# A change to a kernel

A Trainium2 kernel in raw Bass. Each change is traced through the code before it is run; then its result is given, and at the end why.

## The inputs

From the reference program:

~~~python
kernel_name = 'mk_sandwich_d1_jaxref_r8_614a85'
_drawn_inputs = setup_inputs
def setup_inputs(seed: int=0):
    np.random.seed(seed)
    _w = jnp.asarray
    def _L0_attn_setup():
        import jax, jax.numpy as jnp
        import numpy as np
        DIM = 128
        key = jax.random.key(seed)
        kx, kw = jax.random.split(key)
        x = jax.random.normal(kx, (4, 256, DIM), dtype=jnp.float32)
        W_qkv = jax.random.normal(kw, (3 * DIM, DIM), dtype=jnp.float32) * DIM ** (-0.5)
        return {'x': x, 'W_qkv': W_qkv}
    _L0_attn_in = _L0_attn_setup()
    def _L0_ffn_setup():
        import jax, jax.numpy as jnp
        import numpy as np
        D_IN, D_HID = (128, 512)
        def _ternary(key, shape):
            return jax.random.randint(key, shape, -1, 2).astype(jnp.float32)
        def _tlin(x, w, s):
            return jnp.einsum('bsi,oi->bso', x, w) * s
        key = jax.random.key(seed)
        ks = jax.random.split(key, 12)
        inv = lambda fan: 1.0 / np.sqrt(fan).astype(np.float32)
        return {'x': jax.random.normal(ks[0], (4, 256, D_IN), dtype=jnp.float32), 'w1_w': _ternary(ks[1], (D_HID, D_IN)), 'w1_s': jax.random.uniform(ks[2], (D_HID,), dtype=jnp.float32) * inv(D_IN), 'w2_w': _ternary(ks[3], (D_HID, D_IN)), 'w2_s': jax.random.uniform(ks[4], (D_HID,), dtype=jnp.float32) * inv(D_IN), 'h1_w': _ternary(ks[5], (D_HID, D_HID)), 'h1_s': jax.random.uniform(ks[6], (D_HID,), dtype=jnp.float32) * inv(D_HID), 'h2_w': _ternary(ks[7], (D_HID, D_HID)), 'h2_s': jax.random.uniform(ks[8], (D_HID,), dtype=jnp.float32) * inv(D_HID), 'w3_w': _ternary(ks[9], (D_IN, D_HID)), 'w3_s': jax.random.uniform(ks[10], (D_IN,), dtype=jnp.float32) * inv(D_HID)}
    _L0_ffn_in = _L0_ffn_setup()
    _d = {'L0_attn_x': _L0_attn_in['x'], 'L0_attn_W_qkv': _L0_attn_in['W_qkv'], 'L0_ffn_w1_w': _L0_ffn_in['w1_w'], 'L0_ffn_w1_s': _L0_ffn_in['w1_s'], 'L0_ffn_w2_w': _L0_ffn_in['w2_w'], 'L0_ffn_w2_s': _L0_ffn_in['w2_s'], 'L0_ffn_h1_w': _L0_ffn_in['h1_w'], 'L0_ffn_h1_s': _L0_ffn_in['h1_s'], 'L0_ffn_h2_w': _L0_ffn_in['h2_w'], 'L0_ffn_h2_s': _L0_ffn_in['h2_s'], 'L0_ffn_w3_w': _L0_ffn_in['w3_w'], 'L0_ffn_w3_s': _L0_ffn_in['w3_s']}
    _x0 = _d['L0_attn_x']
    _d['L0_attn_x'] = jax.random.normal(jax.random.fold_in(jax.random.key(seed), 1), (8, 256, 128), dtype=_x0.dtype)
    del _x0
    return _d
def setup_inputs(seed=0):
    import zlib
    import numpy as np
    out = dict(_drawn_inputs(seed))
    spreads = {}
    factors = {}
    for name, (base, spread) in spreads.items():
        noise = np.random.default_rng([zlib.crc32(name.encode()), seed]).standard_normal(out[name].shape)
        drawn = base * np.exp(spread * noise) if base else spread * noise
        out[name] = jnp.asarray(drawn.astype(out[name].dtype))
    for name, factor in factors.items():
        out[name] = (out[name] * factor).astype(out[name].dtype)
    return out
~~~

## The kernel

This version passes the check below. Parts that the changes do not touch are left out, as marked.

~~~python
from contextlib import ExitStack
import numpy as np
import concourse.bass as bass
from concourse import mybir
P = 128
BATCHES, SEQ, D = 8, 256, 128
HID = 512
TILES = BATCHES * SEQ // P
KT = HID // P
EPS = 1e-5
SCALE = float(D) ** -0.5
SIZES = (2, 4, 4, 4, 2)
BLOCKS = len(SIZES)
LAST = BLOCKS - 1
TB = max(SIZES)
TOK = TB * P
T0 = [sum(SIZES[:b]) for b in range(BLOCKS + 1)]
G0 = [t // 2 for t in T0]
def width(b):
    return SIZES[b] * P
def tiles(b):
    return slice(T0[b], T0[b + 1])
# ... lines 23 to 25 left out
N_SCALES = 4 * KT + 1
def sandwich_kernel(nc, x, w_attn, w12, h1, h2, w3, scales, out):
    f32, f32r = mybir.dt.float32, mybir.dt.float32r
    ACT, ALU = mybir.ActivationFunctionType, mybir.AluOpType
    AX = mybir.AxisListType.X
    x_view = x.rearrange("g (p j) d -> p g (j d)", j=2)
    out_view = out.rearrange("g (p j) d -> p g (j d)", j=2)
    ctx = ExitStack()
    with ctx:
        def sb(name, shape, dt=f32):
            return ctx.enter_context(nc.sbuf_tensor(name, shape, dt))
        def bank(name):
            return ctx.enter_context(nc.psum_tensor(name, [P, 512], f32))
        def sem(name):
            return ctx.enter_context(nc.semaphore(name))
# ... lines 41 to 54 left out
        low_bits = sb("low_bits", [P, 2 * HID], mybir.dt.bfloat16)
        low_pairs = sb("low_pairs", [P, HID], mybir.dt.bfloat16)
        low_sums = sb("low_sums", [P, 6])
        ones_sq, w3_diag, w3_row = sb("ones_sq", [P, P]), sb("w3_diag", [P, D]), sb("w3_row", [P, D])
        w3_scaled = sb("w3_scaled", [P, KT * D])
        flags = sb("flags", [1, 2])
        LOW_PARTS = ((0, 3), (3, 6))
        xs = sb("xs", [P, TILES, D])
        x1 = sb("x1", [P, TILES, D])
        outs = sb("outs", [P, TILES, D])
        xn2 = sb("xn2", [P, TB, D])
        y_n = sb("y_n", [P, TB, D])
        stats = sb("stats", [P, 4, TILES, 6])
# ... lines 68 to 76 left out
        LN_X, LN_O, LN_X1, LN_Y = range(4)
        x2T_hi, x2T_lo = sb("x2T_hi", [P, TOK], f32r), sb("x2T_lo", [P, TOK], f32r)
        silu1 = sb("silu1", [P, 2, TOK])
        act_full = sb("act_full", [P, KT, TOK])
        a_hi = [sb(f"a{n}_hi", [P, KT, TOK], f32r) for n in (1, 2, 3)]
        a_lo = [sb(f"a{n}_lo", [P, KT, TOK], f32r) for n in (1, 2, 3)]
        yT = sb("yT", [P, TOK])
        F = [bank(f"F{i}") for i in range(4)]
        A = [bank(f"A{i}") for i in range(4)]
# ... lines 86 to 94 left out
        borrowed, odd, even = Lane(), attention_buffers("odd"), attention_buffers("even")
# ... lines 96 to 98 left out
        borrowed.v, borrowed.pT = act_full[:, 1, half:TOK], act_full[:, 3:4, :]
        def up_banks(b, o):
            if b < LAST:
                return F[2 * (o % 2)], F[2 * (o % 2) + 1]
            return ((A[0], A[1]), (A[3], A[2]))[o % 2]
        def gated(b):
            return act_full if b < LAST else odd.pT[:, :, :].rearrange("p g (h t) -> p (g h) t", h=2)
        def full_of(n, b):
            return gated(b) if n == 0 else act_full
        class Banks:
            def __init__(self, xT, gT, v, scores, pT, o, x2T):
                self.xT, self.gT, self.v, self.scores, self.pT, self.o, self.x2T = xT, gT, v, scores, pT, o, x2T
        first_banks = Banks(F[0], F[1], F[2], (F[3],), (F[0],), F[1], F[3])
# ... lines 112 to 138 left out
        o_in_psum, x1_ready, xn2_ready = sem("o_in_psum"), sem("x1_ready"), sem("xn2_ready")
        x2T_in_psum, x2T_hi_ready, x2T_ready = sem("x2T_in_psum"), sem("x2T_hi_ready"), sem("x2T_ready")
        up_in_psum, silu_ready = sem("up_in_psum"), sem("silu_ready")
        h1_in_psum, h2_in_psum, yT_in_psum = sem("h1_in_psum"), sem("h2_in_psum"), sem("yT_in_psum")
        a_full = [sem(f"a{n}_full") for n in (1, 2, 3)]
        a_hi_ready = [sem(f"a{n}_hi_ready") for n in (1, 2, 3)]
        a_lo_pool = [sem(f"a{n}_lo_pool") for n in (1, 2, 3)]
        a_lo_dve = [sem(f"a{n}_lo_dve") for n in (1, 2, 3)]
        yT_ready, y_in_psum = sem("yT_ready"), sem("y_in_psum")
        y_shift_ready, yn_ready, out_ready, last_ready, out_stored = (
            sem("y_shift_ready"), sem("yn_ready"), sem("out_ready"), sem("last_ready"), sem("out_stored"))
        POOL_LO = ((0, 0, 0, 0, 0), (0, 0, 0, 0, 0), (0, 0, 0, 0, 0))
        A1, A2, A3 = range(3)
        def lo_done(n, b, o):
            on_pool = POOL_LO[n]
            if o < on_pool[b]:
                return a_lo_pool[n], sum(on_pool[:b]) + o + 1
            return a_lo_dve[n], KT * b - sum(on_pool[:b]) + o - on_pool[b] + 1
        LOW_ON_DVE = (0, 0, 0, 0, 0, 0)
        def low_half(n):
            if n < 1:
                raw, loaded = w12_raw[:, :], w12_loaded
            elif n < 3:
                raw, loaded = h1_raw[:, 2 * n - 2:2 * n, :].rearrange("p k o -> p (k o)"), h1_loaded
            elif n < 5:
                raw, loaded = h2_raw[:, 2 * n - 6:2 * n - 4, :].rearrange("p k o -> p (k o)"), h2_loaded
            else:
                raw, loaded = w3_raw[:, :], w3_loaded
            return raw.bitcast(mybir.dt.uint16).rearrange("p (n h) -> p n h", h=2)[:, :, 0], loaded
        XT, GT, V, PT = range(4)
        BY_DVE = ((0, 0, 0, 0, 0), (0, 0, 0, 0, 0), (0, 0, 0, 0, 0), (0, 0, 0, 0, 0, 0, 0, 0))
        BY = ((xT_by_act, xT_by_dve), (gT_by_act, gT_by_dve), (v_by_act, v_by_dve), (pT_by_act, pT_by_dve))
        def copied(kind, n):
            e = BY_DVE[kind][n]
            return BY[kind][e], sum(other == e for other in BY_DVE[kind][0:n + 1])
        def wait_copied(engine, kind, n):
            engine.wait_ge(*copied(kind, n))
        def xT_free(engine, b):
            if b > 2:
                engine.wait_ge(scores_ready, G0[b - 1])
                engine.wait_ge(v_in_psum, b - 1)
        def gT_free(engine, b):
            if b > 2:
                engine.wait_ge(scores_ready, G0[b - 1])
        def attended(engine, b):
            if b > 2:
                engine.wait_ge(o_in_psum, G0[b - 1])
        def last_bank(t):
            return (A[2], A[1], A[3], A[0])[t]
        def a_used(n, b):
            return ((h1_in_psum, KT * b), (h2_in_psum, KT * b), (yT_in_psum, b))[n]
        block = ctx.enter_context(nc.Block())
        @block.sync
        def _(sp):
            def load_x(b):
                sp.dma_start(xs[:, tiles(b), :].rearrange("p (g j) d -> p g (j d)", j=2),
                             x_view[:, G0[b]:G0[b + 1], :]).then_inc(x_loaded[b], 16)
            def store(b):
                sp.wait_ge(out_ready, b + 1)
                sp.dma_start(out_view[:, G0[b]:G0[b + 1], :],
                             outs[:, tiles(b), :].rearrange("p (g j) d -> p g (j d)", j=2)).then_inc(out_stored, 16)
            def store_last(t):
                g, j = G0[LAST] + t // 2, t % 2
                sp.wait_ge(last_ready, t + 1)
                sp.dma_start(out_view[:, g, j * D:(j + 1) * D], outs[:, T0[LAST] + t, :]).then_inc(out_stored, 16)
            load_x(0)
            sp.dma_start(wa_raw[:, :], w_attn).then_inc(wa_loaded, 16)
            load_x(1)
            sp.dma_start(sc[:, :], scales).then_inc(sc_loaded, 16)
            load_x(2)
            sp.dma_start(w12_raw[:, :], w12).then_inc(w12_loaded, 16)
            sp.dma_start(h1_raw[:, :, :], h1.rearrange("(k p) o -> p k o", p=P)).then_inc(h1_loaded, 16)
            sp.dma_start(h2_raw[:, :, :], h2.rearrange("(k p) o -> p k o", p=P)).then_inc(h2_loaded, 16)
            load_x(3)
            sp.dma_start(w3_raw[:, :], w3).then_inc(w3_loaded, 16)
            load_x(4)
            store(0)
            store(1)
            store(2)
            store(3)
            store_last(0)
            store_last(1)
            sp.wait_ge(out_stored, 16 * (LAST + SIZES[LAST]))
        @block.gpsimd
        def _(pool):
            nc.gpsimd.memset(warm[:, :], 0.0).then_inc(warm_ready, 1)
            nc.gpsimd.memset(ident[:, :], 0.0).then_inc(zeroed, 1)
            nc.gpsimd.memset(minus_half[:, :], -0.5).then_inc(zeroed, 1)
            nc.gpsimd.memset(ones[:, :], 1.0).then_inc(zeroed, 1)
            nc.gpsimd.memset(ones_sq[:, :], 1.0).then_inc(zeroed, 1)
            pool.wait_ge(zeroed, 4)
            nc.gpsimd.affine_select(out=ident[:, :], in_=ident[:, :], compare_op=ALU.not_equal, fill=1.0, base=0,
                                    pattern=[[-1, P]], channel_multiplier=1).then_inc(ident_ready, 1)
# ... lines 232 to 237 left out
            def round_w3():
                nc.gpsimd.dma_start(w3_hi[:, :], w3).then_inc(w3_rounded, 16)
            def rsqrt(ln, b):
                pool.wait_ge(var_ready[ln], b + 1)
                nc.gpsimd.tensor_tensor(rstd[:, ln, tiles(b)], ve[:, ln, tiles(b)], minus_half[:, 0:SIZES[b]],
                                        ALU.pow).then_inc(rstd_ready[ln], 1)
            def rsqrt_last(t):
                n = T0[LAST] + t
                pool.wait_ge(var_ready[LN_Y], LAST + t + 1)
                nc.gpsimd.tensor_tensor(rstd[:, LN_Y, n:n + 1], ve[:, LN_Y, n:n + 1], minus_half[:, 0:1],
                                        ALU.pow).then_inc(rstd_ready[LN_Y], 1)
            def lo_part(n, b, o):
                c = slice(0, width(b))
                pool.wait_ge(a_hi_ready[n], KT * b + o + 1)
                pool.wait_ge(a_full[n], KT * b + o + 1)
                nc.gpsimd.tensor_tensor(a_lo[n][:, o, c], full_of(n, b)[:, o, c], a_hi[n][:, o, c].bitcast(f32),
                                        ALU.subtract).then_inc(a_lo_pool[n], 1)
            def last_add(b):
                pool.wait_ge(yn_ready, T0[b + 1])
                pool.wait_ge(x1_ready, b + 1)
                nc.gpsimd.tensor_tensor(outs[:, tiles(b), :], y_n[:, 0:SIZES[b], :], x1[:, tiles(b), :], ALU.add).then_inc(out_ready, 1)
            rsqrt(LN_X, 0)
            round_w12()
# ... lines 261 to 277 left out
            rsqrt(LN_X1, 3)
            rsqrt(LN_X, 4)
            rsqrt(LN_Y, 2)
            last_add(2)
            rsqrt(LN_O, 4)
            rsqrt(LN_X1, 4)
            rsqrt(LN_Y, 3)
            last_add(3)
            rsqrt_last(0)
            rsqrt_last(1)
        @block.scalar
        def _(act):
            def hi_from_psum(dst, src, ready, n, done):
                act.wait_ge(ready, n)
                nc.scalar.activation(dst, src, ACT.Copy).then_inc(done, 1)
            def exps(b, g):
                act.wait_ge(max_ready, G0[b] + g + 1)
                if b > 2:
                    act.wait_ge(pT_in_psum, G0[b - 1])
                for j in range(2):
                    t = T0[b] + 2 * g + j
                    nc.scalar.activation(lane(b).probs[:, 2 * g + j, :], banks(b).scores[g][:, j * SEQ:(j + 1) * SEQ], ACT.Exp,
                                         bias=neg_max[:, t:t + 1], accum_out=sums[:, t:t + 1]).then_inc(probs_ready, 1)
            def xT_copy(b):
                c = slice(0, width(b))
                xT_free(act, b)
                hi_from_psum(lane(b).xT[:, c], banks(b).xT[:, c], xT_in_psum, b + 1, xT_by_act)
            def gT_copy(b):
                c = slice(0, width(b))
                gT_free(act, b)
                hi_from_psum(lane(b).gT[:, c], banks(b).gT[:, c], gT_in_psum, b + 1, gT_by_act)
            def v_copy(b):
                c = slice(0, width(b))
                attended(act, b)
                hi_from_psum(lane(b).v[:, c], banks(b).v[:, c], v_in_psum, b + 1, v_by_act)
            def pT_copy(b, g):
                attended(act, b)
                hi_from_psum(lane(b).pT[:, g, :], banks(b).pT[g][:, :], pT_in_psum, G0[b] + g + 1, pT_by_act)
            def x2T_high(b):
                c = slice(0, width(b))
                if b > 0:
                    act.wait_ge(up_in_psum, KT * b)
                hi_from_psum(x2T_hi[:, c], banks(b).x2T[:, c], x2T_in_psum, b + 1, x2T_hi_ready)
            def silu(b, o):
                c = slice(0, width(b))
                act.wait_ge(up_in_psum, KT * b + o + 1)
                if KT * b + o >= 2:
                    act.wait_ge(a_full[A1], KT * b + o - 1)
                if b == 0 and o == 0:
                    act.wait_ge(sc_loaded, 16)
                nc.scalar.activation(silu1[:, o % 2, c], up_banks(b, o)[0][:, c], ACT.Silu,
                                     scale=sc[:, S_W1 + o:S_W1 + o + 1]).then_inc(silu_ready, 1)
            def gelu(n, b, o):
                c = slice(0, width(b))
                s = (S_H1, S_H2)[n - 1] + o
                act.wait_ge((h1_in_psum, h2_in_psum)[n - 1], KT * b + o + 1)
                if n == A2 and b == LAST:
                    act.wait_ge(*lo_done(A3, b - 1, o))
                else:
                    act.wait_ge(*lo_done(n - 1, b, o))
                nc.scalar.activation(act_full[:, o, c], F[o][:, c], ACT.Gelu, scale=sc[:, s:s + 1]).then_inc(a_full[n], 1)
            def gelu_high(n, b, o):
                c = slice(0, width(b))
                s = (S_H1, S_H2)[n - 1] + o
                act.wait_ge((h1_in_psum, h2_in_psum)[n - 1], KT * b + o + 1)
                if b > 0:
                    act.wait_ge(*a_used(n, b))
                nc.scalar.activation(a_hi[n][:, o, c], F[o][:, c], ACT.Gelu, scale=sc[:, s:s + 1]).then_inc(a_hi_ready[n], 1)
            def scaled_yT(b):
                c = slice(0, width(b))
                act.wait_ge(yT_in_psum, b + 1)
                if b > 0:
                    act.wait_ge(y_in_psum, b)
                nc.scalar.activation(yT[:, c], A[2][:, c], ACT.Copy, scale=sc[:, S_W3:S_W3 + 1]).then_inc(yT_ready, 1)
            def y_normalised(b):
                act.wait_ge(y_shift_ready, b + 1)
                if b > 0:
                    act.wait_ge(out_ready, b)
                for t in range(SIZES[b]):
                    n = T0[b] + t
                    nc.scalar.activation(y_n[:, t, :], A[2][:, t * D:(t + 1) * D], ACT.Identity,
                                         bias=y_shift[:, n:n + 1], scale=rstd[:, LN_Y, n:n + 1]).then_inc(yn_ready, 1)
            def low_sum(n):
                half_words, loaded = low_half(n)
                act.wait_ge(loaded, 16)
                before = sum(not dve_has for dve_has in LOW_ON_DVE[0:n])
                if before > 0:
                    act.wait_ge(low_by_act, before)
                columns = KT * D if n == 5 else 2 * HID
                nc.scalar.activation(low_bits[:, 0:columns], half_words, ACT.Copy,
                                     accum_out=low_sums[:, n:n + 1]).then_inc(low_by_act, 1)
            def qk_copy():
                act.wait_ge(qk_summed, 1)
                nc.scalar.activation(qk[:, :], F[3][:, 0:D], ACT.Copy, scale=SCALE).then_inc(qk_ready, 1)
            qk_copy()
            xT_copy(0)
# ... lines 374 to 381 left out
            xT_copy(2)
            low_sum(1)
            low_sum(2)
            gT_copy(2)
            v_copy(2)
            exps(1, 0)
            exps(1, 1)
            exps(2, 0)
            x2T_high(0)
            pT_copy(1, 0)
            pT_copy(1, 1)
            exps(2, 1)
            silu(0, 0)
            silu(0, 1)
            silu(0, 2)
            silu(0, 3)
            low_sum(3)
# ... lines 399 to 485 left out
            gelu_high(A2, 3, 1)
            gelu(A2, 3, 1)
            gelu_high(A2, 3, 2)
            gelu(A2, 3, 2)
            gelu_high(A2, 3, 3)
            gelu(A2, 3, 3)
            gelu_high(A3, 3, 0)
            gelu(A3, 3, 0)
            gelu_high(A3, 3, 1)
            gelu(A3, 3, 1)
            gelu_high(A3, 3, 2)
            gelu(A3, 3, 2)
            gelu_high(A3, 3, 3)
            gelu(A3, 3, 3)
            x2T_high(4)
            silu(4, 0)
            silu(4, 1)
            silu(4, 2)
            silu(4, 3)
            scaled_yT(3)
            y_normalised(3)
            gelu_high(A2, 4, 0)
            gelu(A2, 4, 0)
            gelu_high(A2, 4, 1)
            gelu(A2, 4, 1)
            gelu_high(A2, 4, 2)
            gelu(A2, 4, 2)
            gelu_high(A2, 4, 3)
            gelu(A2, 4, 3)
            gelu(A3, 4, 0)
            gelu(A3, 4, 1)
            gelu(A3, 4, 2)
            gelu(A3, 4, 3)
        @block.vector
        def _(dve):
            links = [0]
            def link(ins):
                links[0] += 1
                ins.then_inc(chain, 1)
                dve.wait_ge(chain, links[0])
            def lo_from(dst, full, hi, hi_sem, n, done):
                dve.wait_ge(hi_sem, n)
                nc.vector.tensor_tensor(dst, full, hi.bitcast(f32), ALU.subtract).then_inc(done, 1)
# ... lines 529 to 537 left out
            def normalise(b, ln, src, dst, done):
                dve.wait_ge(rstd_ready[ln], b + 1)
                for t in range(SIZES[b]):
                    n = T0[b] + t
                    nc.vector.tensor_scalar(dst[:, t, :], src[:, n, :], mv[:, ln, n, 0:1], rstd[:, ln, n:n + 1],
                                            ALU.subtract, ALU.mult).then_inc(done, 1)
            def x_statistics(b):
                dve.wait_ge(x_loaded[b], 16)
                statistics(b, LN_X, lambda t: xs[:, T0[b] + t, :])
                variance(b, LN_X)
            def x_normalised(b):
                if b > 2:
                    dve.wait_ge(xT_in_psum, b - 1)
                normalise(b, LN_X, xs, lane(b).xn, xn_ready)
# ... lines 552 to 558 left out
            def gT_copy(b):
                c = slice(0, width(b))
                gT_free(dve, b)
                copy_from_psum(lane(b).gT[:, c], banks(b).gT[:, c], gT_in_psum, b + 1, gT_by_dve)
            def v_copy(b):
                c = slice(0, width(b))
                attended(dve, b)
                copy_from_psum(lane(b).v[:, c], banks(b).v[:, c], v_in_psum, b + 1, v_by_dve)
            def pT_copy(b, g):
                attended(dve, b)
                copy_from_psum(lane(b).pT[:, g, :], banks(b).pT[g][:, :], pT_in_psum, G0[b] + g + 1, pT_by_dve)
            def maxima(b, g):
                t = T0[b] + 2 * g
                dve.wait_ge(scores_ready, G0[b] + g + 1)
                nc.vector.tensor_reduce(neg_max[:, t:t + 2], banks(b).scores[g][:, :].rearrange("p (j m) -> p j m", j=2),
                                        AX, ALU.max, negate=True).then_inc(max_ready, 1)
# ... lines 575 to 578 left out
            def attention_out(b):
                dve.wait_ge(o_in_psum, G0[b + 1])
                statistics(b, LN_O, lambda t: banks(b).o[:, t * D:(t + 1) * D])
                dve.wait_ge(sums_ready, b + 1)
                nc.vector.tensor_tensor(ve[:, LN_O, tiles(b)], mv[:, LN_O, tiles(b), 1], eps_s2[:, tiles(b)], ALU.add).then_inc(var_ready[LN_O], 1)
            def x1_block(b):
                dve.wait_ge(rstd_ready[LN_O], b + 1)
                for t in range(SIZES[b]):
                    n = T0[b] + t
                    last = nc.vector.scalar_tensor_tensor(x1[:, n, :], banks(b).o[:, t * D:(t + 1) * D], rstd[:, LN_O, n:n + 1],
                                                          xs[:, n, :], ALU.mult, ALU.add)
                last.then_inc(x1_ready, 1)
                nc.vector.tensor_tensor(o_shift[:, tiles(b)], mv[:, LN_O, tiles(b), 0], rstd[:, LN_O, tiles(b)], ALU.mult)
                dve.wait_ge(x1_ready, b + 1)
                statistics(b, LN_X1, lambda t: x1[:, T0[b] + t, :])
                variance(b, LN_X1)
            def x1_normalised(b):
                if b > 0:
                    dve.wait_ge(x2T_in_psum, b)
                normalise(b, LN_X1, x1, xn2, xn2_ready)
            def x2T_low(b):
                c = slice(0, width(b))
                lo_from(x2T_lo[:, c], banks(b).x2T[:, c], x2T_hi[:, c], x2T_hi_ready, b + 1, x2T_ready)
            def gate(b, o):
                c = slice(0, width(b))
                dve.wait_ge(silu_ready, KT * b + o + 1)
                if b == LAST:
                    attended(dve, LAST + 1)
                elif b > 0:
                    dve.wait_ge(*lo_done(A3, b - 1, o))
                nc.vector.scalar_tensor_tensor(gated(b)[:, o, c], up_banks(b, o)[1][:, c], sc[:, S_W2 + o:S_W2 + o + 1],
                                               silu1[:, o % 2, c], ALU.mult, ALU.mult).then_inc(a_full[A1], 1)
            def high(n, b, o):
                c = slice(0, width(b))
                if b > 0 and o == 0:
                    dve.wait_ge(*a_used(n, b))
                dve.wait_ge(a_full[n], KT * b + o + 1)
                nc.vector.tensor_copy(a_hi[n][:, o, c], full_of(n, b)[:, o, c]).then_inc(a_hi_ready[n], 1)
            def low(n, b, o):
                c = slice(0, width(b))
                dve.wait_ge(a_full[n], KT * b + o + 1)
                lo_from(a_lo[n][:, o, c], full_of(n, b)[:, o, c], a_hi[n][:, o, c], a_hi_ready[n], KT * b + o + 1, a_lo_dve[n])
            def y_statistics(b):
                dve.wait_ge(y_in_psum, b + 1)
                statistics(b, LN_Y, lambda t: A[2][:, t * D:(t + 1) * D])
                variance(b, LN_Y)
            def y_shifts(b):
                dve.wait_ge(rstd_ready[LN_Y], b + 1)
                link(nc.vector.tensor_tensor(y_scaled[:, tiles(b)], mv[:, LN_Y, tiles(b), 0], rstd[:, LN_Y, tiles(b)], ALU.mult))
                nc.vector.scalar_tensor_tensor(y_shift[:, tiles(b)], y_scaled[:, tiles(b)], -1.0, o_shift[:, tiles(b)],
                                               ALU.mult, ALU.subtract).then_inc(y_shift_ready, 1)
            def shift_x1(b):
                for t in range(T0[b], T0[b + 1]):
                    nc.vector.tensor_scalar(x1[:, t, :], x1[:, t, :], o_shift[:, t:t + 1], None, ALU.subtract).then_inc(x1_shifted, 1)
# ... lines 633 to 637 left out
            def last_statistics(t):
                n = T0[LAST] + t
                dve.wait_ge(y_in_psum, LAST + t + 1)
                link(nc.vector.bn_stats(stats[:, LN_Y, n, :], last_bank(t)[:, 0:D]))
                link(nc.vector.bn_aggr(mv[:, LN_Y, n, :], stats[:, LN_Y, n, :]))
                nc.vector.tensor_scalar(ve[:, LN_Y, n:n + 1], mv[:, LN_Y, n, 1:2], EPS, None, ALU.add).then_inc(var_ready[LN_Y], 1)
            def last_centred(t):
                n = T0[LAST] + t
                nc.vector.tensor_scalar(outs[:, n, :], last_bank(t)[:, 0:D], mv[:, LN_Y, n, 0:1], None, ALU.subtract).then_inc(y_centred, 1)
# ... lines 647 to 680 left out
            squared_sums(0)
            x_statistics(2)
            x_normalised(2)
            attention_out(0)
            x1_block(0)
            maxima(1, 0)
            maxima(1, 1)
            maxima(2, 0)
            maxima(2, 1)
            x1_normalised(0)
            x2T_low(0)
            copy_flags(0)
            squared_sums(1)
# ... lines 694 to 795 left out
            low(A2, 3, 0)
            low(A2, 3, 1)
            low(A2, 3, 2)
            low(A2, 3, 3)
            attention_out(4)
            x1_block(4)
            low(A3, 3, 0)
            low(A3, 3, 1)
            low(A3, 3, 2)
            low(A3, 3, 3)
            x1_normalised(4)
            x2T_low(4)
            gate(4, 0)
            high(A1, 4, 0)
            low(A1, 4, 0)
            gate(4, 1)
            high(A1, 4, 1)
            low(A1, 4, 1)
            gate(4, 2)
            high(A1, 4, 2)
            low(A1, 4, 2)
            gate(4, 3)
            high(A1, 4, 3)
            low(A1, 4, 3)
            y_statistics(3)
            y_shifts(3)
            shift_x1(4)
            low(A2, 4, 0)
            low(A2, 4, 1)
            low(A2, 4, 2)
            low(A2, 4, 3)
            last_statistics(0)
            last_statistics(1)
            last_centred(0)
            last_centred(1)
            last_out(0)
            last_out(1)
        @block.tensor
        def _(pe):
            flag = {}
            def sum_flags(group):
                if group == 0:
                    pe.wait_ge(x1_ready, 1)
                else:
                    wait_copied(pe, PT, G0[2] - 1)
                parts = range(*LOW_PARTS[group])
                on_dve = sum(LOW_ON_DVE[0:parts[-1] + 1])
                if on_dve > 0:
                    pe.wait_ge(low_by_dve, on_dve)
                if on_dve < parts[-1] + 1:
                    pe.wait_ge(low_by_act, parts[-1] + 1 - on_dve)
                nc.tensor.matmul((F[1], A[1])[group][0:1, 0:len(parts)], ones[:, :], low_sums[:, parts[0]:parts[-1] + 1],
                                 start=True, stop=True).then_inc(flags_in_psum, 1)
            def read_flag(group):
                pe.wait_ge(flags_ready, group + 1)
                flag[group] = pe.value_load(flags[0:1, group:group + 1].bitcast(mybir.dt.int32))
            def x_transposes(b):
                if b == 2:
                    wait_copied(pe, V, 0)
                elif b > 2:
                    if SIZES[b - 1] == 4:
                        wait_copied(pe, PT, G0[b] - 1)
                    if b == 3:
                        pe.wait_ge(flags_ready, 2)
                    else:
                        wait_copied(pe, GT, b - 1)
                for t in range(SIZES[b]):
                    pe.wait_ge(xn_ready, T0[b] + t + 1)
                    last = nc.tensor.transpose(banks(b).xT[:, t * P:(t + 1) * P], lane(b).xn[:, t, :], ident[:, :])
                last.then_inc(xT_in_psum, 1)
            def g_projection(b):
                c = slice(0, width(b))
                wait_copied(pe, XT, b)
                if b == 0:
                    pe.wait_ge(qk_ready, 1)
                nc.tensor.matmul(banks(b).gT[:, c], qk[:, :], lane(b).xT[:, c], start=True, stop=True).then_inc(gT_in_psum, 1)
            def v_projection(b):
                wait_copied(pe, XT, b)
                if b == 0:
                    pe.wait_ge(wa_loaded, 16)
                if b > 1:
                    wait_copied(pe, V, b - 1)
                if b > 2:
                    pe.wait_ge(yn_ready, T0[b - 2])
                for t in range(SIZES[b]):
                    c = slice(t * P, (t + 1) * P)
                    last = nc.tensor.matmul(banks(b).v[:, c], lane(b).xT[:, c], wv, start=True, stop=True)
                last.then_inc(v_in_psum, 1)
            def scores(b, g):
                wait_copied(pe, GT, b)
                if b == 1 and g == 0:
                    pe.wait_ge(w3_row_ready, 1)
                elif b == 2:
                    if g == 0:
                        wait_copied(pe, V, 2)
                    else:
                        pe.wait_ge(probs_ready, T0[2] + 2)
                elif b > 2:
                    pe.wait_ge((x2T_ready, x1_ready)[g], b)
                keys = slice(g * SEQ, (g + 1) * SEQ)
                for j in range(2):
                    c = slice((2 * g + j) * P, (2 * g + j + 1) * P)
                    last = nc.tensor.matmul(banks(b).scores[g][:, j * SEQ:(j + 1) * SEQ], lane(b).gT[:, c], lane(b).xT[:, keys],
                                            start=True, stop=True)
                last.then_inc(scores_ready, 1)
            def probs_transposes(b, g):
                bank = banks(b).pT[g]
                pe.wait_ge(probs_ready, T0[b] + 2 * g + 2)
                if b == 0:
                    wait_copied(pe, XT, 0)
                elif b == 2:
                    pe.wait_ge(*((x2T_ready, b), (flags_ready, 2))[g])
                elif g == 1:
                    wait_copied(pe, GT, b)
                for h in range(2):
                    for j in range(2):
                        c = (2 * h + j) * P
                        last = nc.tensor.transpose(bank[:, c:c + P], lane(b).probs[:, 2 * g + j, h * P:(h + 1) * P], ident[:, :])
                last.then_inc(pT_in_psum, 1)
            def attend(b, g):
                wait_copied(pe, PT, G0[b] + g)
                wait_copied(pe, V, b)
                if b == 0:
                    wait_copied(pe, GT, 0)
                elif g == 0:
                    if SIZES[b] == 4 and b != 2:
                        pe.wait_ge(probs_ready, T0[b + 1])
                    elif b > 1:
                        pe.wait_ge(x1_ready, b)
                for j in range(2):
                    c = slice((2 * g + j) * D, (2 * g + j + 1) * D)
                    for h in range(2):
                        last = nc.tensor.matmul(banks(b).o[:, c], lane(b).pT[:, g, (2 * h + j) * P:(2 * h + j + 1) * P],
                                                lane(b).v[:, (2 * g + h) * D:(2 * g + h + 1) * D], start=(h == 0), stop=(h == 1))
                last.then_inc(o_in_psum, 1)
            def x2_transposes(b):
                for t in range(SIZES[b]):
                    pe.wait_ge(xn2_ready, T0[b] + t + 1)
                    last = nc.tensor.transpose(banks(b).x2T[:, t * P:(t + 1) * P], xn2[:, t, :], ident[:, :])
                last.then_inc(x2T_in_psum, 1)
            def slow_branch(n, groups, lo_again):
                with pe.If(flag[n] != 0):
                    for out, terms in groups:
                        for k, (_, w_raw, x_hi, _) in enumerate(terms):
                            nc.tensor.matmul(out, w_raw, x_hi.bitcast(f32), start=(k == 0), stop=False, skip_group_check=True)
                        for k, (w_hi, _, _, x_lo) in enumerate(terms[:lo_again]):
                            nc.tensor.matmul(out, w_hi, x_lo, start=False, stop=False, skip_group_check=True)
# ... lines 943 to 976 left out
            def bank_free(n, b, slices):
                if n == A1:
                    for o in slices:
                        if b == LAST:
                            pe.wait_ge(a_full[A3], KT * (b - 1) + o + 1)
                        else:
                            pe.wait_ge(a_full[A1], KT * b + 3 + o // 2)
                elif n == A2:
                    for o in slices:
                        pe.wait_ge(a_full[A2], KT * b + o + 1)
                else:
                    wait_copied(pe, V, min(b + 2, BLOCKS - 1))
                    if b == 0 and SIZES[2] == 4:
                        pe.wait_ge(probs_ready, T0[3])
                    if b > 0:
                        pe.wait_ge(yn_ready, T0[b])
                    if b == LAST - 1:
                        pe.wait_ge(a_full[A1], KT * LAST + KT)
            def high_terms(n, b, groups, ks):
                for k in ks:
                    pe.wait_ge(a_hi_ready[n], KT * b + k + 1)
                    if b == 0 and k == 0:
                        pe.wait_ge((h1_rounded, h2_rounded, w3_rounded)[n], 16)
                    for out, terms in groups:
                        nc.tensor.matmul(out, terms[k][0], terms[k][2], start=(k == 0), stop=False)
            def low_terms(n, b, groups, ks):
                last = []
                for k in ks:
                    pe.wait_ge(*lo_done(n, b, k))
                    last = [nc.tensor.matmul(out, terms[k][0], terms[k][3], start=False, stop=(k == KT - 1)) for out, terms in groups]
                return last
            def begin(n, b, slices, early):
                groups = groups_of(n, b, slices)
                bank_free(n, b, slices)
                high_terms(n, b, groups, range(early))
                low_terms(n, b, groups, range(early))
            def end(n, b, slices, early):
                groups = groups_of(n, b, slices)
                if early == 0:
                    bank_free(n, b, slices)
                high_terms(n, b, groups, range(early, KT))
                slow_branch((0, 1, 1)[n], groups, early)
                for last in low_terms(n, b, groups, range(early, KT)):
                    last.then_inc((h1_in_psum, h2_in_psum, yT_in_psum)[n], 1)
            def last_down(t, k):
                pe.wait_ge(a_full[A3], KT * LAST + k + 1)
                if k == 0 and t == 0:
                    pe.wait_ge(w3_scaled_ready, 1)
                    pe.wait_ge(yn_ready, T0[LAST])
                elif k == 0:
                    wait_copied(pe, GT, LAST)
                    if SIZES[LAST - 1] == 4:
                        wait_copied(pe, PT, G0[LAST] - 1)
                last = nc.tensor.matmul(last_bank(t)[:, 0:D], act_full[:, k, t * P:(t + 1) * P], w3_scaled[:, k * D:(k + 1) * D],
                                        start=(k == 0), stop=(k == KT - 1))
                if k == KT - 1:
                    last.then_inc(y_in_psum, 1)
            def w3_broadcast():
                pe.wait_ge(w3_diag_ready, 1)
                nc.tensor.matmul(A[3][:, 0:D], ones_sq[:, :], w3_diag[:, :], start=True, stop=True).then_inc(w3_row_in_psum, 1)
            def y_transposes(b):
                pe.wait_ge(yT_ready, b + 1)
                for t in range(SIZES[b]):
                    last = nc.tensor.transpose(A[2][:, t * P:(t + 1) * P], yT[:, t * P:(t + 1) * P], ident[:, :])
                last.then_inc(y_in_psum, 1)
# ... lines 1042 to 1057 left out
            probs_transposes(0, 0)
            g_projection(1)
            v_projection(1)
            x_transposes(2)
            attend(0, 0)
            scores(1, 0)
            scores(1, 1)
            g_projection(2)
            v_projection(2)
            scores(2, 0)
            scores(2, 1)
            x2_transposes(0)
            sum_flags(0)
            read_flag(0)
            probs_transposes(1, 0)
            probs_transposes(1, 1)
            up(0, 0)
            up(0, 1)
            up(0, 2)
            up(0, 3)
            sum_flags(1)
            read_flag(1)
            attend(1, 0)
            attend(1, 1)
            begin(A1, 0, (0, 1), 3)
            end(A1, 0, (0, 1), 3)
            end(A1, 0, (2,), 0)
            end(A1, 0, (3,), 0)
            begin(A2, 0, (0, 1), 3)
            end(A2, 0, (0, 1), 3)
# ... lines 1088 to 1146 left out
            probs_transposes(4, 0)
            begin(A1, 3, (0, 1), 3)
            end(A1, 3, (0, 1), 3)
            end(A1, 3, (2,), 0)
            end(A1, 3, (3,), 0)
            attend(4, 0)
            begin(A2, 3, (0, 1), 3)
            end(A2, 3, (0, 1), 3)
            end(A2, 3, (2,), 0)
            end(A2, 3, (3,), 0)
            x2_transposes(4)
            up(4, 0)
            up(4, 1)
            up(4, 2)
            up(4, 3)
            begin(A3, 3, (0,), 3)
            end(A3, 3, (0,), 3)
            y_transposes(3)
            begin(A1, 4, (0, 1), 3)
            end(A1, 4, (0, 1), 3)
            end(A1, 4, (2,), 0)
            end(A1, 4, (3,), 0)
            begin(A2, 4, (0, 1), 3)
            end(A2, 4, (0, 1), 3)
            end(A2, 4, (2,), 0)
            end(A2, 4, (3,), 0)
            last_down(0, 0)
            last_down(0, 1)
            last_down(0, 2)
            last_down(0, 3)
            last_down(1, 0)
            last_down(1, 1)
            last_down(1, 2)
            last_down(1, 3)
def kernel(**inputs):
# ... lines 1182 to 1196 left out
    args = [nc.dram_tensor(name, v.shape, mybir.dt.from_np(v.dtype), kind="ExternalInput").ap() for name, v in arrays.items()]
    out = nc.dram_tensor("out", (BATCHES, SEQ, D), mybir.dt.float32, kind="ExternalOutput").ap()
# ... lines 1199 to 1202 left out
~~~

## The check

Each version is built for the chip and then run in the instruction-level simulator with its race detector on. The run must end, and the outputs must be finite and agree with the reference within bounds. A version can fail by a data race, a semaphore race, a deadlock, NaN or inf, wrong values, a read of memory that it has not written, or a refusal by the build. The simulator fills memory that was never written with NaN and refuses most reads of bytes that still belong to an earlier tile.

## Change 1, to the kernel above

~~~diff
--- before.py
+++ after.py
@@ -9,7 +9,7 @@
 KT = HID // P
 EPS = 1e-5
 SCALE = float(D) ** -0.5
-SIZES = (2, 4, 4, 4, 2)
+SIZES = (2, 2, 4, 4, 2, 2)
 BLOCKS = len(SIZES)
 LAST = BLOCKS - 1
 TB = max(SIZES)
@@ -58,7 +58,7 @@
         ones_sq, w3_diag, w3_row = sb("ones_sq", [P, P]), sb("w3_diag", [P, D]), sb("w3_row", [P, D])
         w3_scaled = sb("w3_scaled", [P, KT * D])
         flags = sb("flags", [1, 2])
-        LOW_PARTS = ((0, 3), (3, 6))
+        LOW_PARTS = ((0, 1), (1, 6))
         xs = sb("xs", [P, TILES, D])
         x1 = sb("x1", [P, TILES, D])
         outs = sb("outs", [P, TILES, D])
@@ -102,7 +102,7 @@
                 return F[2 * (o % 2)], F[2 * (o % 2) + 1]
             return ((A[0], A[1]), (A[3], A[2]))[o % 2]
         def gated(b):
-            return act_full if b < LAST else odd.pT[:, :, :].rearrange("p g (h t) -> p (g h) t", h=2)
+            return act_full if b < LAST else (odd, even)[LAST % 2].pT[:, :, :].rearrange("p g (h t) -> p (g h) t", h=2)
         def full_of(n, b):
             return gated(b) if n == 0 else act_full
         class Banks:
@@ -142,18 +142,27 @@
         h1_in_psum, h2_in_psum, yT_in_psum = sem("h1_in_psum"), sem("h2_in_psum"), sem("yT_in_psum")
         a_full = [sem(f"a{n}_full") for n in (1, 2, 3)]
         a_hi_ready = [sem(f"a{n}_hi_ready") for n in (1, 2, 3)]
+        a1_hi_by_act = sem("a1_hi_by_act")
         a_lo_pool = [sem(f"a{n}_lo_pool") for n in (1, 2, 3)]
         a_lo_dve = [sem(f"a{n}_lo_dve") for n in (1, 2, 3)]
         yT_ready, y_in_psum = sem("yT_ready"), sem("y_in_psum")
         y_shift_ready, yn_ready, out_ready, last_ready, out_stored = (
             sem("y_shift_ready"), sem("yn_ready"), sem("out_ready"), sem("last_ready"), sem("out_stored"))
-        POOL_LO = ((0, 0, 0, 0, 0), (0, 0, 0, 0, 0), (0, 0, 0, 0, 0))
+        last_stored = sem("last_stored")
+        POOL_LO = ((0, 0, 0, 0, 0, 0), (0, 0, 0, 0, 0, 0), (0, 0, 0, 0, 0, 0))
         A1, A2, A3 = range(3)
         def lo_done(n, b, o):
             on_pool = POOL_LO[n]
             if o < on_pool[b]:
                 return a_lo_pool[n], sum(on_pool[:b]) + o + 1
             return a_lo_dve[n], KT * b - sum(on_pool[:b]) + o - on_pool[b] + 1
+        HIGH_ON_ACT = (0, 0, 0, 0, 0, 0, 0, 0, 0, 0, 0, 0, 0, 0, 0, 0, 0, 0, 0, 0, 0, 0, 0, 0)
+        def hi_done(n, b, o):
+            i = KT * b + o
+            if n == A1:
+                on_act = HIGH_ON_ACT[i]
+                return (a_hi_ready[A1], a1_hi_by_act)[on_act], sum(e == on_act for e in HIGH_ON_ACT[0:i + 1])
+            return a_hi_ready[n], i + 1
         LOW_ON_DVE = (0, 0, 0, 0, 0, 0)
         def low_half(n):
             if n < 1:
@@ -166,7 +175,7 @@
                 raw, loaded = w3_raw[:, :], w3_loaded
             return raw.bitcast(mybir.dt.uint16).rearrange("p (n h) -> p n h", h=2)[:, :, 0], loaded
         XT, GT, V, PT = range(4)
-        BY_DVE = ((0, 0, 0, 0, 0), (0, 0, 0, 0, 0), (0, 0, 0, 0, 0), (0, 0, 0, 0, 0, 0, 0, 0))
+        BY_DVE = ((0, 0, 0, 0, 0, 0), (0, 0, 0, 0, 0, 0), (0, 0, 0, 0, 0, 0), (0, 0, 0, 0, 0, 0, 0, 0))
         BY = ((xT_by_act, xT_by_dve), (gT_by_act, gT_by_dve), (v_by_act, v_by_dve), (pT_by_act, pT_by_dve))
         def copied(kind, n):
             e = BY_DVE[kind][n]
@@ -212,13 +221,15 @@
             load_x(3)
             sp.dma_start(w3_raw[:, :], w3).then_inc(w3_loaded, 16)
             load_x(4)
+            load_x(5)
             store(0)
             store(1)
             store(2)
             store(3)
+            store(4)
             store_last(0)
-            store_last(1)
-            sp.wait_ge(out_stored, 16 * (LAST + SIZES[LAST]))
+            sp.wait_ge(out_stored, 16 * (LAST + SIZES[LAST] - 1))
+            sp.wait_ge(last_stored, 16)
         @block.gpsimd
         def _(pool):
             nc.gpsimd.memset(warm[:, :], 0.0).then_inc(warm_ready, 1)
@@ -248,7 +259,7 @@
                                         ALU.pow).then_inc(rstd_ready[LN_Y], 1)
             def lo_part(n, b, o):
                 c = slice(0, width(b))
-                pool.wait_ge(a_hi_ready[n], KT * b + o + 1)
+                pool.wait_ge(*hi_done(n, b, o))
                 pool.wait_ge(a_full[n], KT * b + o + 1)
                 nc.gpsimd.tensor_tensor(a_lo[n][:, o, c], full_of(n, b)[:, o, c], a_hi[n][:, o, c].bitcast(f32),
                                         ALU.subtract).then_inc(a_lo_pool[n], 1)
@@ -281,8 +292,13 @@
             last_add(2)
             rsqrt(LN_O, 4)
             rsqrt(LN_X1, 4)
+            rsqrt(LN_X, 5)
             rsqrt(LN_Y, 3)
             last_add(3)
+            rsqrt(LN_O, 5)
+            rsqrt(LN_X1, 5)
+            rsqrt(LN_Y, 4)
+            last_add(4)
             rsqrt_last(0)
             rsqrt_last(1)
         @block.scalar
@@ -327,6 +343,12 @@
                     act.wait_ge(sc_loaded, 16)
                 nc.scalar.activation(silu1[:, o % 2, c], up_banks(b, o)[0][:, c], ACT.Silu,
                                      scale=sc[:, S_W1 + o:S_W1 + o + 1]).then_inc(silu_ready, 1)
+            def high(n, b, o):
+                c = slice(0, width(b))
+                if b > 0:
+                    act.wait_ge(*a_used(n, b))
+                act.wait_ge(a_full[n], KT * b + o + 1)
+                nc.scalar.activation(a_hi[n][:, o, c], full_of(n, b)[:, o, c], ACT.Copy).then_inc(a1_hi_by_act, 1)
             def gelu(n, b, o):
                 c = slice(0, width(b))
                 s = (S_H1, S_H2)[n - 1] + o
@@ -343,6 +365,10 @@
                 if b > 0:
                     act.wait_ge(*a_used(n, b))
                 nc.scalar.activation(a_hi[n][:, o, c], F[o][:, c], ACT.Gelu, scale=sc[:, s:s + 1]).then_inc(a_hi_ready[n], 1)
+            def store_last(t):
+                g, j = G0[LAST] + t // 2, t % 2
+                act.wait_ge(last_ready, t + 1)
+                nc.scalar.dma_start(out_view[:, g, j * D:(j + 1) * D], outs[:, T0[LAST] + t, :]).then_inc(last_stored, 16)
             def scaled_yT(b):
                 c = slice(0, width(b))
                 act.wait_ge(yT_in_psum, b + 1)
@@ -389,7 +415,6 @@
             exps(2, 0)
             x2T_high(0)
             pT_copy(1, 0)
-            pT_copy(1, 1)
             exps(2, 1)
             silu(0, 0)
             silu(0, 1)
@@ -489,6 +514,7 @@
             gelu(A2, 3, 2)
             gelu_high(A2, 3, 3)
             gelu(A2, 3, 3)
+            xT_copy(5)
             gelu_high(A3, 3, 0)
             gelu(A3, 3, 0)
             gelu_high(A3, 3, 1)
@@ -497,13 +523,17 @@
             gelu(A3, 3, 2)
             gelu_high(A3, 3, 3)
             gelu(A3, 3, 3)
+            gT_copy(5)
+            v_copy(5)
             x2T_high(4)
             silu(4, 0)
             silu(4, 1)
+            scaled_yT(3)
             silu(4, 2)
             silu(4, 3)
-            scaled_yT(3)
             y_normalised(3)
+            exps(5, 0)
+            pT_copy(5, 0)
             gelu_high(A2, 4, 0)
             gelu(A2, 4, 0)
             gelu_high(A2, 4, 1)
@@ -512,10 +542,34 @@
             gelu(A2, 4, 2)
             gelu_high(A2, 4, 3)
             gelu(A2, 4, 3)
+            gelu_high(A3, 4, 0)
             gelu(A3, 4, 0)
+            gelu_high(A3, 4, 1)
             gelu(A3, 4, 1)
+            gelu_high(A3, 4, 2)
             gelu(A3, 4, 2)
+            gelu_high(A3, 4, 3)
             gelu(A3, 4, 3)
+            x2T_high(5)
+            silu(5, 0)
+            silu(5, 1)
+            silu(5, 2)
+            silu(5, 3)
+            scaled_yT(4)
+            y_normalised(4)
+            gelu_high(A2, 5, 0)
+            gelu(A2, 5, 0)
+            gelu_high(A2, 5, 1)
+            gelu(A2, 5, 1)
+            gelu_high(A2, 5, 2)
+            gelu(A2, 5, 2)
+            gelu_high(A2, 5, 3)
+            gelu(A2, 5, 3)
+            gelu(A3, 5, 0)
+            gelu(A3, 5, 1)
+            gelu(A3, 5, 2)
+            gelu(A3, 5, 3)
+            store_last(1)
         @block.vector
         def _(dve):
             links = [0]
@@ -610,14 +664,14 @@
                                                silu1[:, o % 2, c], ALU.mult, ALU.mult).then_inc(a_full[A1], 1)
             def high(n, b, o):
                 c = slice(0, width(b))
-                if b > 0 and o == 0:
+                if b > 0:
                     dve.wait_ge(*a_used(n, b))
                 dve.wait_ge(a_full[n], KT * b + o + 1)
                 nc.vector.tensor_copy(a_hi[n][:, o, c], full_of(n, b)[:, o, c]).then_inc(a_hi_ready[n], 1)
             def low(n, b, o):
                 c = slice(0, width(b))
                 dve.wait_ge(a_full[n], KT * b + o + 1)
-                lo_from(a_lo[n][:, o, c], full_of(n, b)[:, o, c], a_hi[n][:, o, c], a_hi_ready[n], KT * b + o + 1, a_lo_dve[n])
+                lo_from(a_lo[n][:, o, c], full_of(n, b)[:, o, c], a_hi[n][:, o, c], *hi_done(n, b, o), a_lo_dve[n])
             def y_statistics(b):
                 dve.wait_ge(y_in_psum, b + 1)
                 statistics(b, LN_Y, lambda t: A[2][:, t * D:(t + 1) * D])
@@ -684,7 +738,6 @@
             attention_out(0)
             x1_block(0)
             maxima(1, 0)
-            maxima(1, 1)
             maxima(2, 0)
             maxima(2, 1)
             x1_normalised(0)
@@ -799,6 +852,8 @@
             low(A2, 3, 3)
             attention_out(4)
             x1_block(4)
+            x_statistics(5)
+            x_normalised(5)
             low(A3, 3, 0)
             low(A3, 3, 1)
             low(A3, 3, 2)
@@ -811,6 +866,7 @@
             gate(4, 1)
             high(A1, 4, 1)
             low(A1, 4, 1)
+            maxima(5, 0)
             gate(4, 2)
             high(A1, 4, 2)
             low(A1, 4, 2)
@@ -819,11 +875,38 @@
             low(A1, 4, 3)
             y_statistics(3)
             y_shifts(3)
-            shift_x1(4)
+            squared_sums(5)
             low(A2, 4, 0)
             low(A2, 4, 1)
             low(A2, 4, 2)
             low(A2, 4, 3)
+            attention_out(5)
+            x1_block(5)
+            low(A3, 4, 0)
+            low(A3, 4, 1)
+            low(A3, 4, 2)
+            low(A3, 4, 3)
+            x1_normalised(5)
+            x2T_low(5)
+            gate(5, 0)
+            high(A1, 5, 0)
+            low(A1, 5, 0)
+            gate(5, 1)
+            high(A1, 5, 1)
+            low(A1, 5, 1)
+            gate(5, 2)
+            high(A1, 5, 2)
+            low(A1, 5, 2)
+            gate(5, 3)
+            high(A1, 5, 3)
+            low(A1, 5, 3)
+            y_statistics(4)
+            y_shifts(4)
+            shift_x1(5)
+            low(A2, 5, 0)
+            low(A2, 5, 1)
+            low(A2, 5, 2)
+            low(A2, 5, 3)
             last_statistics(0)
             last_statistics(1)
             last_centred(0)
@@ -994,7 +1077,7 @@
                         pe.wait_ge(a_full[A1], KT * LAST + KT)
             def high_terms(n, b, groups, ks):
                 for k in ks:
-                    pe.wait_ge(a_hi_ready[n], KT * b + k + 1)
+                    pe.wait_ge(*hi_done(n, b, k))
                     if b == 0 and k == 0:
                         pe.wait_ge((h1_rounded, h2_rounded, w3_rounded)[n], 16)
                     for out, terms in groups:
@@ -1015,7 +1098,7 @@
                 if early == 0:
                     bank_free(n, b, slices)
                 high_terms(n, b, groups, range(early, KT))
-                slow_branch((0, 1, 1)[n], groups, early)
+                slow_branch(1, groups, early)
                 for last in low_terms(n, b, groups, range(early, KT)):
                     last.then_inc((h1_in_psum, h2_in_psum, yT_in_psum)[n], 1)
             def last_down(t, k):
@@ -1061,7 +1144,6 @@
             x_transposes(2)
             attend(0, 0)
             scores(1, 0)
-            scores(1, 1)
             g_projection(2)
             v_projection(2)
             scores(2, 0)
@@ -1070,7 +1152,6 @@
             sum_flags(0)
             read_flag(0)
             probs_transposes(1, 0)
-            probs_transposes(1, 1)
             up(0, 0)
             up(0, 1)
             up(0, 2)
@@ -1078,7 +1159,6 @@
             sum_flags(1)
             read_flag(1)
             attend(1, 0)
-            attend(1, 1)
             begin(A1, 0, (0, 1), 3)
             end(A1, 0, (0, 1), 3)
             end(A1, 0, (2,), 0)
@@ -1150,26 +1230,48 @@
             end(A1, 3, (2,), 0)
             end(A1, 3, (3,), 0)
             attend(4, 0)
+            x_transposes(5)
             begin(A2, 3, (0, 1), 3)
             end(A2, 3, (0, 1), 3)
             end(A2, 3, (2,), 0)
             end(A2, 3, (3,), 0)
+            g_projection(5)
+            v_projection(5)
             x2_transposes(4)
             up(4, 0)
             up(4, 1)
+            scores(5, 0)
+            begin(A3, 3, (0,), 3)
+            end(A3, 3, (0,), 3)
             up(4, 2)
             up(4, 3)
-            begin(A3, 3, (0,), 3)
-            end(A3, 3, (0,), 3)
             y_transposes(3)
+            probs_transposes(5, 0)
             begin(A1, 4, (0, 1), 3)
             end(A1, 4, (0, 1), 3)
             end(A1, 4, (2,), 0)
             end(A1, 4, (3,), 0)
+            attend(5, 0)
             begin(A2, 4, (0, 1), 3)
             end(A2, 4, (0, 1), 3)
             end(A2, 4, (2,), 0)
             end(A2, 4, (3,), 0)
+            x2_transposes(5)
+            up(5, 0)
+            up(5, 1)
+            up(5, 2)
+            up(5, 3)
+            begin(A3, 4, (0,), 3)
+            end(A3, 4, (0,), 3)
+            y_transposes(4)
+            begin(A1, 5, (0, 1), 3)
+            end(A1, 5, (0, 1), 3)
+            end(A1, 5, (2,), 0)
+            end(A1, 5, (3,), 0)
+            begin(A2, 5, (0, 1), 3)
+            end(A2, 5, (0, 1), 3)
+            end(A2, 5, (2,), 0)
+            end(A2, 5, (3,), 0)
             last_down(0, 0)
             last_down(0, 1)
             last_down(0, 2)
~~~

### Trace

1. The diff in order.
- `SIZES` becomes `(2, 2, 4, 4, 2, 2)`: `T0` = 0, 2, 4, 8, 12, 14, 16; `G0` = 0, 1, 2, 4, 6, 7, 8; `LAST` = 5.
- `LOW_PARTS` changes the flag groups.
- `gated` picks a lane's `pT` by parity.
- New semaphores are `a1_hi_by_act` and `last_stored`; new tables are `HIGH_ON_ACT` and `hi_done`. `POOL_LO` and `BY_DVE` get a sixth entry.
- SP gets `load_x(5)` and `store(4)`, and loses `store_last(1)`.
- Pool gets `rsqrt` calls for blocks 4 and 5 and `last_add(4)`.
- ACT gets `high` (uncalled in the printed calls), `store_last` and block 5. It loses `pT_copy(1, 1)`.
- DVE: `high` waits at each `o`, `low` uses `hi_done`, block 5 is added and `maxima(1, 1)` removed.
- PE: `end` calls `slow_branch(1, ...)` for every `n`. `scores(1, 1)`, `probs_transposes(1, 1)` and `attend(1, 1)` are removed, block 5 is added, and `begin/end(A3, 3)` moves between `up(4, 1)` and `up(4, 2)`.

2. Flags. Group 0 now sums only column 0. Its wait is `low_by_act` at 1. Group 1 sums columns 1 to 5 and waits at 6. `sum_flags` writes `0:len(parts)`, so 1 and 5 columns. `copy_flags` is unseen in part. With `slow_branch(1, ...)`, A1 uses flag 1, read before `begin(A1, 0, ...)`. `h1` belongs to parts 1 and 2, both in group 1, so that is consistent. For group 1, `wait_copied(pe, PT, G0[2] - 1)` is PT index 1, which is `pT_copy(1, 0)`. This closes.

3. `gated(5)`. `(odd, even)[1]` is `even`. The gate at LAST waits `attended(dve, 6)`, so `o_in_psum >= G0[5] = 7`, meaning block 4 is attended. The lane function is left out, but the old pairing (LAST 4 with `odd`) agrees with a parity choice. Four rows of 256 hold width 256.

4. `hi_done`. With all zeros it gives `a_hi_ready[A1]` and `i + 1`, the old count. It has 24 entries for 6 * 4 indices. It closes.

5. Stores. `out_stored` receives five block stores plus `store_last(0)`, 6 * 16 = 96. The wait is 16 * (5 + 2 - 1) = 96. `last_stored` reaches 16 from the ACT DMA, which waits `last_ready` 2. The counts agree.

6. Does the moved A3 of block 3 hang? PE runs `up(4, 0)`, `up(4, 1)`, `scores(5, 0)`, then A3. `bank_free` for A3 waits for V index 5, `v_copy(5)`, which ACT runs before `x2T_high(4)`. It waits `yn_ready` T0[3] = 8. At b = 3, `b == LAST - 1` is false. A3's lows come from `low(A3, 3, ...)`, before `x1_normalised(4)` on DVE. ACT's `scaled_yT(3)` stands after `silu(4, 1)`, which needs only `up(4, 1)`. No cycle is visible. At b = 4, `a_full[A1] >= 24` needs `gate(5, 3)`. Its `up(5, 3)` precedes that A3 on PE, and `scaled_yT(4)` follows `silu(5, 3)`. It closes.

7. `x_transposes(5)` waits `wait_copied(pe, GT, 4)` and `xn_ready` 15 and 16. `x_normalised(5)` waits `xT_in_psum >= 4` and LN_X `rstd_ready` 6. Pool reaches `rsqrt(LN_X, 5)` after `rsqrt(LN_X1, 4)`, whose variance comes from `x1_block(4)`, earlier on DVE. There is no cycle.

8. Block 1 lost its second group. Are all its instructions removed? Removed: PE `scores(1, 1)`, `probs_transposes(1, 1)`, `attend(1, 1)`; DVE `maxima(1, 1)`; ACT `pT_copy(1, 1)`. The passing ACT stream prints `v_copy(2)`, `exps(1, 0)`, `exps(1, 1)`, `exps(2, 0)`, `x2T_high(0)`. The ACT hunk begins at old line 389, `exps(2, 0)`. Counting from the `xT_copy(2)` at 382, `exps(1, 1)` is line 388, in no hunk. It stays.

9. Its trip in the new version. `act.wait_ge(max_ready, G0[b] + g + 1)` is `max_ready >= 3`. DVE's maxima are now block 0's, (1, 0), then (2, 0), so the third is `maxima(2, 0)`. PE's `scores(2, 0)` waits for V index 2, copied by ACT before `exps(1, 0)`. The wait is met, with no hang. The instruction runs for t = 4 and 5, which are now block 2's tiles. It reads `banks(1).scores[1]`, which no `scores(1, 1)` wrote, and adds 2 to `probs_ready`. Whether that bank was written earlier depends on left-out lines.

10. Effect on `probs_ready`. After block 0 it is 2, after `exps(1, 0)` 4, after the leftover 6, after `exps(2, 0)` 8, after `exps(2, 1)` 10. PE's `scores(2, 1)` waits `pe.wait_ge(probs_ready, T0[2] + 2)` = 6, meant as the end of `exps(2, 0)`. Now the leftover `exps(1, 1)` meets it, before `exps(2, 0)` has run.

11. Does `scores(2, 1)` touch the bank that `exps(2, 0)` reads? The banks of block 2 are left out, but the waits point to one. `scores(2, 0)` waits for V index 2, the copy out of the v bank. `bank_free` for A3, whose output `A[2]` is read by `scaled_yT`, waits for V and, for `SIZES[2] == 4`, for `probs_ready` T0[3]. So v and block 2's last scores share `A[2]`. The wait in `scores(2, 1)` for exactly `exps(2, 0)` fits both groups in `A[2]`. PE may then write `A[2]` while ACT's `exps(2, 0)` reads it. The Trainium skill's PSUM page says a TensorE write and a ScalarE read on one bank and quadrant at once raise a collision. Nothing else orders them: `scores(2, 1)` has otherwise `wait_copied(pe, GT, 2)`, already passed.

12. Later waits inherit the surplus. `probs_transposes(2, 1)` waits `T0[2] + 4` = 8, reached after `exps(2, 0)`, while the probabilities it reads come from `exps(2, 1)`. `probs_transposes(3, 0)` waits 10, met already by `exps(2, 1)`. Each such read of `probs` lacks this semaphore's ordering. PE's position may delay it, but not for every block.

13. NaN from step 9. `sums[:, 4:6]` is rewritten by `exps(2, 0)` on the same in-order queue, and `probs[:, 2:4]` of that lane has no block 1 reader left. So stale or NaN data there need not reach the output, though a read of an unwritten bank could be reported itself.

14. Weighing. The leftover `exps(1, 1)` breaks the count that guards `A[2]` and later `probs`. The missing order between `scores(2, 1)` and `exps(2, 0)` is present on every schedule. An unwritten or NaN read by the leftover itself would be met slightly sooner, but rests on unseen banks. The forecast is a data race.

Verdict before the run: it fails with a data race (chance of passing: 4 in 100).

### Result

The version read memory that it had not written, or went out of bounds.

~~~text
RuntimeError: Attempt to read data for psum tensor A0 (id: 5) accessed memory that's uninitialized
~~~

## Trying a fix

Steps 8 and 9 found the fault: the leftover `exps(1, 1)`. The message's uninitialized read of psum tensor A0 (id 5) is likely its read of `banks(1).scores[1]`, since `scores(1, 1)` is gone. The repair must remove the call, which also restores step 10's `probs_ready` count.

~~~diff
--- before.py
+++ after.py
@@ -412,5 +412,4 @@
             v_copy(2)
             exps(1, 0)
-            exps(1, 1)
             exps(2, 0)
             x2T_high(0)
~~~

Without the call no printed instruction reads block 1's second scores bank, and `probs_ready` goes 2, 4, 8, 12, 14, 16, so `scores(2, 1)` again waits at 6 for `exps(2, 0)`. No other wait depends on the removed increments. The remaining risk is a fault in a left-out line or in block 5's bank ordering, hidden until now; the printed waits of that block agree, so a pass is likely. Chance of passing: 88 in 100.

The patched version passed the check.

The run confirms that deleting the leftover call clears the uninitialized read and lets the whole version pass; the patched version was not run on a chip. It cures the fault, adds no wait and gives up no part of the change, since block 1 has no second group. The line that makes `banks(1).scores[1]` A0 is left out. The run supports it, since the deleted call reads no other PSUM bank and the A0 error went with it. If the bank is A0, one sentence before the run was too wide: `silu(5, 0)` and `silu(5, 2)` also read `A[0]` through `up_banks`, but after `up` has written it.

## Why change 1 failed

The rule that decides the case is that an `activation` such as the one in `exps` may not read memory that nothing has written; it comes from the check. In the passing kernel `SIZES[1]` was 4, so `scores(1, 1)` filled the bank first.

A chip would likely be harmed too (not run). The stale read itself lands in `sums` columns that `exps(2, 0)` rewrites. The surplus is worse: `probs_transposes(3, 0)` waits for 10, which `exps(2, 1)` already reaches, and its `elif g == 1` wait does not apply. Unless a wait in the left-out PE calls holds it back, PE can therefore transpose `probs` before `exps(3, 0)` writes them.

The trace in hindsight. Steps 8 and 9 found the right instruction. Step 14 ranked it wrongly, setting the unwritten read aside as resting on "unseen banks". The race of steps 10 and 11 needs `probs_ready` at 6, and only the second increment of the leftover `exps(1, 1)` supplies that early. Both of its reads must finish before `scores(2, 1)` can start early, so the uninitialized read comes first on every schedule.

The printed `scores` does not settle whether the bank was wholly fresh. For b = 1 it waits `w3_row_ready` only at g == 0, but both groups wait for `gT_copy(1)`, which could also cover an earlier user of the bank. Such a user, if it was the two-tile `xT` or `gT` of block 1, would now fill only columns 0 to 255, and the leftover's second read takes columns 256 to 511.

What step 12 says of `probs_ready` is true, but its example of `probs_transposes(2, 1)` is no race. That call also waits `(flags_ready, 2)`. That needs `low_by_act` at 6, hence `low_sum(3)`, which ACT issues after `exps(2, 1)`. For `probs_transposes(3, 0)` no printed wait replaces the lost order.

The collision in `A[2]` was inferred and not run. The patched version does not have it, because without the leftover `probs_ready` reaches 6 only through `exps(2, 0)`.

To carry over. When a block loses a group, check every engine's stream for that group's calls: a leftover reader can have its wait met by another block's increments and read a bank whose writer was removed. When a later race depends on that leftover's own increments, rank the leftover's read first.
